# A change to a kernel

A Trainium2 kernel in raw Bass. Each change is traced through the code before it is run; then its result is given, and at the end why.

## The inputs

From the reference program:

~~~python
kernel_name = 'mk_adj_preln_d4_adj_r2_8f47ef'
~~~

The reference program's inputs, by name, type and shape:

~~~text
x: float32 [16, 512, 128]
adj: float32 [512, 512]
L0_gnn_W1: float32 [256, 128]
L0_gnn_b1: float32 [256]
L0_gnn_g1: float32 [256]
L0_gnn_be1: float32 [256]
L0_gnn_W2: float32 [128, 256]
L0_gnn_b2: float32 [128]
L0_gnn_g2: float32 [128]
L0_gnn_be2: float32 [128]
L1_gnn_Wg0: float32 [128, 128]
L1_gnn_bg0: float32 [128]
L1_gnn_Wg1: float32 [128, 128]
L1_gnn_bg1: float32 [128]
L1_gnn_Wih: float32 [4, 512, 128]
L1_gnn_Whh: float32 [4, 512, 128]
L1_gnn_bih: float32 [4, 512]
L1_gnn_bhh: float32 [4, 512]
L2_gnn_alpha_train: float32 [512]
L2_gnn_w: float32 [128, 128]
L2_gnn_d: float32 [128]
L2_gnn_fc_in_w: float32 [128, 128]
L2_gnn_fc_in_b: float32 [128]
L3_gnn_W1: float32 [128, 256]
L3_gnn_W2: float32 [256, 512]
L3_gnn_W3: float32 [512, 128]
~~~

## The kernel

This version passes the check below. Parts that the changes do not touch are left out, as marked.

~~~python
import numpy as np
def graph_stack_kernel(nc, d):
    import concourse.bass as bass
    from concourse import mybir
    from concourse.alu_op_type import AluOpType as ALU
    from contextlib import ExitStack, contextmanager
    from math import comb
    ACT = mybir.ActivationFunctionType
    AX = mybir.AxisListType
    f32, f32r = mybir.dt.float32, mybir.dt.float32r
    B, N, D = d["x"].shape
    P = 128
    NT = N // P
    C1 = d["L0_gnn_W1"].shape[0] // P
# ... lines 15 to 22 left out
    QUADS = B // 4
# ... lines 24 to 34 left out
    def as_f32(ap):
        return ap.bitcast(f32)
    def products(out, w, m, first, last):
        nc.tensor.matmul(out, w[0], m[0], start=first, stop=False)
        nc.tensor.matmul(out, w[0], m[1], start=False, stop=False)
        return nc.tensor.matmul(out, w[1], m[0], start=False, stop=last)
    with ExitStack() as top:
        def sb(ctx, name, shape, dt=f32, side=None):
            return ctx.enter_context(nc.sbuf_tensor(name, shape, dt, side=side))
        def sb2(ctx, name, shape, side=None):
            return sb(ctx, name + "_hi", shape, f32r, side), sb(ctx, name + "_lo", shape, f32r, side)
        in_stage = []
        windows = [sorted(nc.free_semaphores)[38 * n:38 * (n + 1)] for n in range(4)]
        def sem(ctx, name):
            in_stage.append(nc.alloc_semaphore(name=name, num=windows[0][len(in_stage)]))
            return in_stage[-1]
# ... lines 51 to 57 left out
        bank = [top.enter_context(nc.psum_tensor(f"bank{i}", [P, 512], f32)) for i in range(8)]
# ... lines 59 to 75 left out
        def col(name, i=0):
            a, n = rows[name]
            return vec[:, a + i:a + i + 1]
# ... lines 79 to 82 left out
        def wait_apart(eng, semaphore, value):
            eng.wait_ge(semaphore, value)
            for engine, passed in s_passed:
                if engine is eng:
                    eng.sem_inc(passed, 1)
# ... lines 88 to 107 left out
        def ln_std(act, ln, q):
            act.wait_ge(ln.mv_ready, q + 1)
            nc.scalar.activation(std[:], mv[:, :, :, 1], ACT.Sqrt, bias=eps_col[:]).then_inc(ln.std_ready, 1)
# ... lines 111 to 119 left out
        def ln_apply(act, ln, s, q, of=None):
# ... lines 121 to 123 left out
            for t in range(NT):
                last = nc.scalar.activation(XN[s][:, t], X[:, bass.ds(2 * of + s, 1), t].rearrange("p a f -> p (a f)"), ACT.Relu,
                                            bias=shift[:, s, t:t + 1], scale=rstd[:, s, t:t + 1])
            last.then_inc(ln.xn_ready[s], 1)
        def ln_split(eng, ln, s, q, used=None, used_at=None):
            if used is not None:
                eng.wait_ge(used, used_at)
            wait_apart(eng, ln.xn_ready[s], q + 1)
            eng.tensor_copy(HN[s][0][:], XN[s][:]).then_inc(ln.hi_ready[s], 1)
            eng.wait_ge(ln.hi_ready[s], q + 1)
            eng.tensor_tensor(HN[s][1][:], XN[s][:], as_f32(HN[s][0][:]), ALU.subtract).then_inc(ln.ready[s], 1)
# ... lines 135 to 138 left out
        def ln_first_stats(dve, ln):
            for s in range(2):
                dve.sem_inc(ln.ready[s], 1)
# ... lines 142 to 145 left out
        def ln_taken(eng, ln):
            if eng is nc.vector:
                counts = ((ln.stats_ready, 1), (ln.mv_ready, 1), (ln.rstd_ready, 2))
            elif eng is nc.scalar:
# ... lines 150 to 152 left out
            for semaphore, n in counts:
                eng.sem_inc(semaphore, n)
        def ln_split_all(pool, ln, used, per=1):
            ln_taken(pool, ln)
            ln_split(pool, ln, 0, 1, used, per)
            with pool.Fori(0, PAIRS - 2) as q:
# ... lines 159 to 161 left out
        def all_pairs(eng, pair):
            pair(0, True, 3)
            with eng.Fori(0, PAIRS - 4) as j:
# ... lines 165 to 167 left out
        def aggregate(out, h, matT):
            for m in range(NT):
                last = products(out, (h[0][:, m], h[1][:, m]), (matT[0][:, m], matT[1][:, m]), m == 0, m == NT - 1)
            return last
        lstm = top.enter_context(ExitStack())
        w_n = sb(lstm, "w_n", [P, D])
        fc_n = sb(lstm, "fc_n", [P, D])
        WihT = sb2(lstm, "WihT", [P, SKIPS, GATES * D])
        WhhT = sb2(lstm, "WhhT", [P, SKIPS - 1, GATES * D])
        l1 = lstm.enter_context(ExitStack())
# ... lines 178 to 188 stand in the diff
        bn = sb(l0, "bn", [P, C1 + 1, 2])
        bn_std = sb(l0, "bn_std", [P, C1 + 1])
        bn_rstd = sb(l0, "bn_rstd", [P, C1 + 1])
        bn_scale = sb(l0, "bn_scale", [P, C1 + 1])
        bn_shift = sb(l0, "bn_shift", [P, C1 + 1])
        l0a = l0.enter_context(ExitStack())
        AhT = sb2(l0a, "AhT", [P, NT, N])
        with stage() as c:
            A = H1[:, 0, 0:NT]
            wih = H1[:, 0, 4:4 + SKIPS].rearrange("p l (g k) -> p l g k", g=GATES)
            whh = H1[:, 0, 8:8 + SKIPS].rearrange("p l (g k) -> p l g k", g=GATES)
            vrows = sb(c, "vrows", [NVEC, P])
            bg0_row = sb(c, "bg0_row", [1, D])
            w1n = sb(c, "w1n", [P, C1, D])
            w2n = sb(c, "w2n", [P, C1 * P])
            wgn = sb(c, "wgn", [P, 2, D])
# ... lines 205 to 223 left out
            s_hi = sem(c, "weight_hi_ready")
            s_lo = sem(c, "weight_lo_ready")
            s_wg = sem(c, "gcn_weights_hi_ready")
# ... lines 227 to 234 left out
            s_AhT = sem(c, "scaled_adj_transposed")
            s_Ahhi = sem(c, "AhT_hi_ready")
            s_bc = sem(c, "broadcasts_ready")
# ... lines 238 to 244 stand in the diff
            block = c.enter_context(nc.Block())
            @block.sync
            def _(sp):
                def load_x(q):
                    return sp.dma_start(X[:, 4 * q:4 * q + 4], d["x"][4 * q:4 * q + 4].rearrange("b (t p) f -> p b t f", p=P))
                sp.dma_start(A, d["adj"].rearrange("(t p) n -> p t n", p=P)).then_inc(s_A, 16)
                load_x(0).then_inc(s_x0, 16)
                srcs = {"bih": d["L1_gnn_bih"], "bhh": d["L1_gnn_bhh"]}
                for name in ("bih", "bhh"):
                    a, n = rows[name]
                    sp.dma_start(vrows[a:a + n, :], srcs[name].rearrange("l (g p) -> (l g) p", p=P)).then_inc(s_vec, 16)
                for name, key in (("b1", "L0_gnn_b1"), ("g1", "L0_gnn_g1"), ("be1", "L0_gnn_be1"), ("b2", "L0_gnn_b2"),
                                  ("g2", "L0_gnn_g2"), ("be2", "L0_gnn_be2"), ("bg1", "L1_gnn_bg1"),
                                  ("d", "L2_gnn_d"), ("fcb", "L2_gnn_fc_in_b")):
                    a, n = rows[name]
                    sp.dma_start(vrows[a:a + n, :], d[key].rearrange("(r p) -> r p", p=P)).then_inc(s_vec, 16)
                sp.dma_start(wih, d["L1_gnn_Wih"].rearrange("l (g p) k -> p l g k", p=P)).then_inc(s_lw, 16)
                sp.dma_start(whh, d["L1_gnn_Whh"].rearrange("l (g p) k -> p l g k", p=P)).then_inc(s_lw, 16)
                for q in range(1, QUADS):
                    load_x(q).then_inc(s_x, 16)
                sp.dma_start(adj[:], d["adj"].rearrange("(t p) n -> p t n", p=P)).then_inc(s_x, 16)
                sp.dma_start(w_n[:], d["L2_gnn_w"]).then_inc(s_x, 16)
                sp.dma_start(fc_n[:], d["L2_gnn_fc_in_w"]).then_inc(s_x, 16)
            @block.scalar
            def _(act):
                act.dma_start(alpha_half[:], d["L2_gnn_alpha_train"].rearrange("(t p) -> p t", p=P), allow_slow_non_contiguous=True).then_inc(s_alpha, 16)
                act.dma_start(w1n[:], d["L0_gnn_W1"].rearrange("(c p) k -> p c k", p=P)).then_inc(s_w, 16)
                act.dma_start(w2n[:], d["L0_gnn_W2"]).then_inc(s_w, 16)
                act.dma_start(wgn[:, 0], d["L1_gnn_Wg0"]).then_inc(s_w, 16)
                act.dma_start(wgn[:, 1], d["L1_gnn_Wg1"]).then_inc(s_w, 16)
                act.dma_start(bg0_row[:], d["L1_gnn_bg0"].rearrange("(a n) -> a n", a=1)).then_inc(s_w, 16)
                act.wait_ge(s_alpha, 16)
                nc.scalar.activation(alpha_half[:], alpha_half[:], ACT.Sigmoid).then_inc(s_sig, 1)
                for u in range(NT):
                    act.wait_ge(s_AT, u + 1)
                    nc.scalar.activation(AT[0][:, u], bank[u][:], ACT.Copy).then_inc(s_AThi, 1)
# ... lines 281 to 287 stand in the diff
                    act.wait_ge(s_dinv, 1)
                    nc.scalar.activation(AhT[0][:, u], bank[u][:], ACT.Copy, scale=dinv[:, u:u + 1]).then_inc(s_Ahhi, 1)
                ln_std(act, ln, 0)
                for j, (tiles, dst) in enumerate(w_jobs):
                    if j in (2, 5):
                        ln_apply(act, ln, j // 3, 0)
                    act.wait_ge(s_tr, j + 1)
                    nc.scalar.activation(dst[0], bank[4 + j % W_BANKS][:, 0:P * len(tiles)], ACT.Copy).then_inc(s_hi, 1)
            @block.gpsimd
            def _(pool):
                nc.gpsimd.memset(ident[:], 0.0).then_inc(s_const, 1)
                nc.gpsimd.memset(ones[:], 1.0).then_inc(s_const, 1)
                nc.gpsimd.memset(eps_col[:], EPS).then_inc(s_const, 1)
                pool.wait_ge(s_const, 3)
                nc.gpsimd.affine_select(out=ident[:], in_=ident[:], compare_op=ALU.not_equal, fill=1.0, base=0,
                                        pattern=[[-1, P]], channel_multiplier=1).then_inc(s_const, 1)
                pool.wait_ge(s_sig, 1)
                nc.gpsimd.tensor_scalar(alpha_half[:], alpha_half[:], 0.5 * DT, None, ALU.mult).then_inc(s_sig, 1)
# ... lines 306 to 312 stand in the diff
            def _(pe):
                pe.wait_ge(s_const, 4)
                pe.wait_ge(s_A, 16)
# ... lines 316 to 320 left out
                nc.tensor.matmul(bank[4][:, 0:D], ones[0:1, :], bg0_row[:], start=True, stop=True)
# ... lines 322 to 336 left out
                for j, (tiles, dst) in enumerate(w_jobs):
                    if j == 3:
                        pe.wait_ge(s_vecs, 1)
                    if j >= W_BANKS:
                        pe.wait_ge(s_lo, j - W_BANKS + 1)
                    for i, tile in enumerate(tiles):
                        last = nc.tensor.transpose(bank[4 + j % W_BANKS][:, i * P:(i + 1) * P], tile, ident[:])
                    last.then_inc(s_tr, 1)
            @block.vector
            def _(dve):
# ... lines 347 to 349 left out
                nc.vector.tensor_reduce(rowsum[:], A, AX.X, ALU.add).then_inc(s_sum, 1)
# ... lines 351 to 354 left out
                nc.vector.tensor_reduce(diag[:], diag_blocks[:], AX.X, ALU.add).then_inc(s_sum, 1)
                for u in range(NT):
                    dve.wait_ge(s_AThi, u + 1)
                    nc.vector.tensor_reduce(colsum[:, u:u + 1], bank[u][:], AX.X, ALU.add).then_inc(s_sum, 1)
                dve.wait_ge(s_sum, 3 + NT)
                nc.vector.scalar_tensor_tensor(out=deg[:], in0=rowsum[:], scalar=1.0, in1=colsum[:],
                                               op0=ALU.add, op1=ALU.add).then_inc(s_sum, 1)
                dve.wait_ge(s_sum, 4 + NT)
                nc.vector.tensor_tensor(deg[:], deg[:], diag[:], ALU.subtract).then_inc(s_deg, 1)
                for u in range(NT):
                    dve.wait_ge(s_AThi, u + 1)
                    nc.vector.tensor_tensor(AT[1][:, u], bank[u][:], as_f32(AT[0][:, u]), ALU.subtract).then_inc(s_ATlo, 1)
                dve.wait_ge(s_dstd, 1)
                nc.vector.reciprocal(dinv[:], dstd[:]).then_inc(s_dinv, 1)
                for t in range(NT):
                    last = nc.vector.tensor_tensor(A[:, t, t * P:(t + 1) * P], A[:, t, t * P:(t + 1) * P], ident[:], ALU.add)
# ... lines 371 to 381 left out
                nc.vector.tensor_tensor(lstm_bias[:], vec[:, a:a + 4 * SKIPS], vec[:, b:b + 4 * SKIPS], ALU.add).then_inc(s_vecs, 1)
                dve.wait_ge(s_bc, 1)
                for t in range(NT):
                    last = nc.vector.tensor_scalar(bias_g0[:, t], bank[4][:, 0:D], rowsum[:, t:t + 1], None, ALU.mult)
                last.then_inc(s_bc, 1)
                nc.vector.tensor_scalar(bias_g1[:], bank[5][:], col("bg1"), None, ALU.mult).then_inc(s_bc, 1)
                for u in range(NT):
                    dve.wait_ge(s_Ahhi, u + 1)
                    nc.vector.scalar_tensor_tensor(out=AhT[1][:, u], in0=bank[u][:], scalar=dinv[:, u:u + 1],
                                                   in1=as_f32(AhT[0][:, u]), op0=ALU.mult, op1=ALU.subtract)
# ... lines 392 to 397 stand in the diff
                dve.wait_ge(s_x, 16 * (QUADS + 2))
        with stage() as c:
            AG = [sb2(c, f"AG{s}", [P, N]) for s in range(2)]
            ln = LN(c, "l0")
# ... lines 402 to 410 left out
            def _(pe):
                def agg(q, s):
                    pe.wait_ge(ln.ready[s], q + 2)
                    aggregate(bank[s][:], HN[s], AhT).then_inc(s_agg, 1)
                def pair(q, first, left):
                    for s in range(2):
                        b = 2 * q + s
                        pe.wait_ge(s_alo, b + 1)
                        for h in range(C1):
                            pe.wait_ge(s_h1, C1 * b + h + 1)
                            products(bank[2 + 2 * s + h][:], (W1T[0][:, h * P:(h + 1) * P], W1T[1][:, h * P:(h + 1) * P]),
                                     (AG[s][0][:], AG[s][1][:]), True, True).then_inc(s_w1, 1)
                        if left:
                            agg(q + 1, s)
                agg(0, 0)
                agg(0, 1)
                all_pairs(pe, pair)
            @block.scalar
            def _(act):
                def agg_hi(q, s):
                    act.wait_ge(s_agg, 2 * q + s + 1)
                    nc.scalar.activation(AG[s][0][:], bank[s][:], ACT.Copy).then_inc(s_ahi, 1)
                def h1(q, s):
                    b = 2 * q + s
                    for h in range(C1):
                        wait_apart(act, s_w1, C1 * b + h + 1)
                        out = H1[:, h, bass.ds(b, 1)].rearrange("p a n -> p (a n)")
                        nc.scalar.activation(out, bank[2 + 2 * s + h][:], ACT.Identity, bias=col("b1", h)).then_inc(s_h1, 1)
# ... lines 439 to 451 left out
                act.sem_inc(s_h1, FREE)
# ... lines 453 to 461 left out
            def _(pool):
                ln_split_all(pool, ln, s_agg)
            @block.vector
            def _(dve):
                def agg_lo(q, s):
                    dve.wait_ge(s_ahi, 2 * q + s + 1)
                    nc.vector.tensor_tensor(AG[s][1][:], bank[s][:], as_f32(AG[s][0][:]), ALU.subtract).then_inc(s_alo, 1)
                def h1_stats(q, s):
                    b = 2 * q + s
                    for h in range(C1):
                        dve.wait_ge(s_h1, FREE + C1 * b + h + 1)
                        nc.vector.bn_stats(st1[:, h, bass.ds(b, 1)].rearrange("p a k -> p (a k)"),
                                           H1[:, h, bass.ds(b, 1)].rearrange("p a n -> p (a n)"))
# ... lines 475 to 489 left out
                ln_stats(dve, ln, 2)
                agg_lo(0, 1)
                all_pairs(dve, pair)
# ... lines 493 to 510 stand in the diff
            @block.scalar
            def _(act):
                act.wait_ge(s_mv, 1)
                nc.scalar.activation(bn_std[:, 0:C1], bn[:, 0:C1, 1], ACT.Sqrt, bias=eps_col[:]).then_inc(s_std, 1)
                act.wait_ge(s_sc, 4)
# ... lines 516 to 544 stand in the diff
                    last = nc.vector.bn_aggr(bn[:, h], st1[:, h].rearrange("p b k -> p (b k)"))
                last.then_inc(s_mv, 1)
                dve.wait_ge(s_std, 1)
                nc.vector.reciprocal(bn_rstd[:, 0:C1], bn_std[:, 0:C1]).then_inc(s_sc, 1)
                dve.wait_ge(s_sc, 1)
                g, be = rows["g1"][0], rows["be1"][0]
                nc.vector.tensor_tensor(bn_scale[:, 0:C1], bn_rstd[:, 0:C1], vec[:, g:g + C1], ALU.mult).then_inc(s_sc, 1)
                dve.wait_ge(s_sc, 2)
# ... lines 553 to 600 stand in the diff
            s_mv = sem(c, "bn2_mv_ready")
            s_std = sem(c, "bn2_std_ready")
            s_sc = sem(c, "bn2_scale_ready")
            s_y = sem(c, "bn2_applied")
# ... lines 605 to 609 left out
            def _(act):
                act.wait_ge(s_mv, 1)
                nc.scalar.activation(bn_std[:, C1:C1 + 1], bn[:, C1, 1:2], ACT.Sqrt, bias=eps_col[:]).then_inc(s_std, 1)
                act.wait_ge(s_sc, 4)
                def normed(i):
                    for s in range(4):
                        b = 4 * i + s
                        wait_apart(act, s_t, b + 1)
                        nc.scalar.activation(Y2[s][:], H1[:, 0, bass.ds(b, 1)].rearrange("p a n -> p (a n)"), ACT.Identity,
                                             bias=bn_shift[:, C1:C1 + 1], scale=bn_scale[:, C1:C1 + 1]).then_inc(s_y, 1)
                with act.Fori(0, QUADS - 1) as i:
                    normed(i)
                ln_std(act, ln, 0)
                normed(QUADS - 1)
                ln_apply(act, ln, 0, 0)
                ln_apply(act, ln, 1, 0)
            @block.tensor
            def _(pe):
                pe.sem_inc(s_t, 4)
                with pe.Fori(0, QUADS) as i:
                    for s in range(4):
                        b = 4 * i + s
                        pe.wait_ge(s_y, b + 1)
                        pe.wait_ge(s_x, b + 1)
                        for t in range(NT):
                            last = nc.tensor.transpose(bank[s][:, t * P:(t + 1) * P], Y2[s][:, t * P:(t + 1) * P], ident[:])
                        last.then_inc(s_t, 1)
            @block.vector
            def _(dve):
                dve.sem_inc(s_x, 4)
                nc.vector.bn_aggr(bn[:, C1], st2[:].rearrange("p b k -> p (b k)")).then_inc(s_mv, 1)
# ... lines 641 to 643 left out
                nc.vector.tensor_tensor(bn_scale[:, C1:C1 + 1], bn_rstd[:, C1:C1 + 1], col("g2"), ALU.mult).then_inc(s_sc, 1)
# ... lines 645 to 647 left out
                nc.vector.tensor_tensor(bn_shift[:, C1:C1 + 1], col("be2"), bn_shift[:, C1:C1 + 1], ALU.subtract).then_inc(s_sc, 1)
                def add(i):
                    for s in range(4):
                        b = 4 * i + s
                        dve.wait_ge(s_t, 4 + b + 1)
                        xb = X[:, bass.ds(b, 1)].rearrange("p a t f -> p (a t f)")
                        nc.vector.tensor_tensor(xb, bank[s][:], xb, ALU.add).then_inc(s_x, 1)
                add(0)
                dve.wait_ge(s_x, 4 + 2)
                ln_first_stats(dve, ln)
                add(1)
                ln_rstd(dve, ln, 0)
                with dve.Fori(0, QUADS - 2) as i:
                    add(i + 2)
                ln_first_split(dve, ln)
        l0.close()
        l2 = top.enter_context(ExitStack())
        H = sb(l2, "H", [P, B, N], side="right")
        Z1 = sb2(l2, "Z1", [P, 4, NT, D], side="right")
        Pn = adj
        Pns = tuple(part[:].rearrange("p a t f -> p a (t f)") for part in Z1)
        with stage() as c:
# ... lines 670 to 672 left out
            AG = [sb2(c, f"AG1_{s}", [P, N]) for s in range(2)]
            T1 = [sb(c, f"T1_{s}", [P, NT, D]) for s in range(2)]
            G1 = [sb2(c, f"G1_{s}", [P, NT, D]) for s in range(2)]
            AG2 = [sb2(c, f"AG2_{s}", [P, N]) for s in range(2)]
            T2 = [sb(c, f"T2_{s}", [P, N]) for s in range(2)]
            ln = LN(c, "l1")
            s_a1 = sem(c, "l1_first_aggregated")
# ... lines 680 to 685 stand in the diff
            s_a2 = sem(c, "l1_second_aggregated")
            s_a2hi = sem(c, "l1_second_agg_hi_ready")
            s_a2lo = sem(c, "l1_second_agg_lo_ready")
            s_g1 = sem(c, "l1_wg1_done")
            s_t2 = sem(c, "l1_second_sum_ready")
# ... lines 691 to 693 left out
            def _(pe):
                def agg1(q, s):
                    pe.wait_ge(ln.ready[s], q + 2)
                    aggregate(bank[s][:], HN[s], AT).then_inc(s_a1, 1)
                def wg0(q, s):
# ... lines 699 to 713 stand in the diff
                        wg1(q - 1, 1)
                    if left:
                        agg1(q + 1, 0)
# ... lines 717 to 727 left out
            def _(act):
                def agg1_hi(q, s):
                    act.wait_ge(s_a1, 2 * q + s + 1)
                    nc.scalar.activation(AG[s][0][:], bank[s][:], ACT.Copy).then_inc(s_a1hi, 1)
                def h1_hi(q, s):
                    act.wait_ge(s_t1, 2 * q + s + 1)
                    nc.scalar.activation(G1[s][0][:], T1[s][:], ACT.Relu).then_inc(s_h1hi, 1)
                def agg2_hi(q, s):
                    act.wait_ge(s_a2, 2 * q + s + 1)
                    nc.scalar.activation(AG2[s][0][:], bank[4 + s][:], ACT.Copy).then_inc(s_a2hi, 1)
                def H_out(q, s):
                    b = 2 * q + s
                    wait_apart(act, s_t2, 2 + b + 1)
                    nc.scalar.activation(H[:, bass.ds(b, 1)].rearrange("p a n -> p (a n)"), T2[s][:], ACT.Relu).then_inc(s_H, 1)
# ... lines 742 to 760 left out
                act.sem_inc(s_H, 2)
# ... lines 762 to 772 left out
            def _(pool):
                ln_split_all(pool, ln, s_a1)
                for t in range(NT):
                    nc.gpsimd.tensor_scalar(Pn[:, t], adj[:, t], alpha_half[:, t:t + 1], None, ALU.mult).then_inc(s_Pn, 1)
                    nc.gpsimd.tensor_scalar(Pdiag[:, t], ident[:], diag_col[:, t:t + 1], None, ALU.mult).then_inc(s_Pn, 1)
                for t in range(NT):
                    blk = Pn[:, t, t * P:(t + 1) * P]
                    pool.wait_ge(s_Pn, 2 * t + 2)
                    nc.gpsimd.tensor_tensor(blk, blk, Pdiag[:, t], ALU.add).then_inc(s_Pn, 1)
                for t in range(NT):
                    pool.wait_ge(s_Pn, 2 * NT + t + 1)
                    nc.gpsimd.tensor_copy(Pns[0][:, t], Pn[:, t]).then_inc(s_Pnhi, 1)
                for t in range(NT):
                    pool.wait_ge(s_Pnhi, t + 1)
                    nc.gpsimd.tensor_tensor(Pns[1][:, t], Pn[:, t], as_f32(Pns[0][:, t]), ALU.subtract)
            @block.vector
            def _(dve):
                def agg1_lo(q, s):
# ... lines 791 to 799 stand in the diff
                                                   op0=ALU.max, op1=ALU.subtract).then_inc(s_h1lo, 1)
                def agg2_lo(q, s):
                    dve.wait_ge(s_a2hi, 2 * q + s + 1)
                    nc.vector.tensor_tensor(AG2[s][1][:], bank[4 + s][:], as_f32(AG2[s][0][:]), ALU.subtract).then_inc(s_a2lo, 1)
# ... lines 804 to 810 stand in the diff
                        t2(q - 1, 0)
                    t1(q, 0)
                    if not first:
# ... lines 814 to 826 left out
                dve.sem_inc(s_t2, 2)
# ... lines 828 to 836 left out
        class Span:
            def __init__(self, p, before):
                self.p = p
                self.W = N // p
# ... lines 841 to 857 left out
            def columns(self, h, i, t, s):
                p = self.p
                return h[:, bass.ds((2 * i + s) * self.CB, self.CB), t:t + (self.W - 1) * p + 1:p]
# ... lines 861 to 883 left out
        with stage() as c:
# ... lines 885 to 923 left out
            def _(pool):
                def split_x(w, i, t, s):
                    n = w.done(i, t)
                    hi, lo = (w.view(part) for part in slot(w, i, t, s))
# ... lines 928 to 936 left out
                    nc.gpsimd.tensor_copy(hi, x).then_inc(s_xhi[s], 1)
                    pool.wait_ge(s_xhi[s], n + 1)
                    nc.gpsimd.tensor_tensor(lo, x, as_f32(hi), ALU.subtract).then_inc(s_x[s], 1)
# ... lines 940 to 970 left out
            def _(pe):
# ... lines 972 to 986 left out
                def beside_p1(k):
# ... lines 988 to 990 left out
                    elif k == 2:
                        pe.wait_ge(s_PTlo, 3)
                        nc.tensor.transpose(bank[1][:, 0:D], w_n[:], ident[:]).then_inc(s_wt, 1)
# ... lines 994 to 1031 left out
            def _(act):
                def gate_out(w, i, t, s, n, g):
                    act.wait_ge(s_mm[s], w.gates(i, t) + n + 1)
                    out = gate_g[s] if g == G_ else bank[4 * s + g]
                    nc.scalar.activation(out[:, 0:w.CC], bank[4 * s + g][:, 0:w.CC], ACT.Tanh if g == G_ else ACT.Sigmoid,
                                         bias=lstm_bias[:, 4 * (w.p - 1) + g:4 * (w.p - 1) + g + 1]).then_inc(s_gate[s], 1)
# ... lines 1038 to 1049 left out
                for s in range(2):
                    act.sem_inc(s_gate[s], 4)
# ... lines 1052 to 1055 left out
            def _(dve):
                def new_cell(w, i, t, s):
# ... lines 1058 to 1062 left out
                    else:
# ... lines 1064 to 1068 left out
                        nc.vector.tensor_tensor(c_, i_, c_, ALU.add).then_inc(s_cell[s], 1)
# ... lines 1070 to 1074 left out
                def split_h(w, i, t, s):
                    if t < w.p - 1:
# ... lines 1077 to 1079 left out
                        nc.vector.tensor_tensor(hs[s][1][:, 0:w.CC], bank[4 * s + O_][:, 0:w.CC], as_f32(hs[s][0][:, 0:w.CC]),
                                                ALU.subtract).then_inc(s_h[s], 1)
# ... lines 1082 to 1096 left out
                def split_PT(u):
# ... lines 1098 to 1100 left out
                    nc.vector.tensor_tensor(PT[1][:, u], bank[1 + 4 * (u % 2)][:], as_f32(PT[0][:, u]), ALU.subtract).then_inc(s_PTlo, 1)
                def chain_copy(i):
                    dve.wait_ge(s_chain, i + 1)
                    n = 3 if i < STEPS else 2
                    nc.vector.tensor_copy(C[:, STEPS - i, 0:n].rearrange("p c d -> p (c d)"), fill_bank(i)[:, 0:n * D]).then_inc(s_Q, 1)
                def beside_p1(k):
                    if k < 2:
                        split_PT(2 + k)
                    elif k == 3:
                        dve.wait_ge(s_wt, 1)
                        dve.wait_ge(s_wts, 1)
                        nc.vector.tensor_copy(wT[:], bank[1][:, 0:D]).then_inc(s_wts, 1)
                        nc.vector.tensor_scalar(wTd[:], bank[1][:, 0:D], d_col[:], DT, ALU.mult, ALU.mult).then_inc(s_wts, 1)
                    elif 4 <= k <= 4 + STEPS:
                        chain_copy(k - 4)
                    elif k == 5 + STEPS:
                        nc.vector.tensor_reduce(p1[:], Pn[:], AX.X, ALU.add).then_inc(s_p1, 1)
# ... lines 1118 to 1123 left out
                nc.vector.tensor_scalar(d_col[:], col("d"), 0.0, 1.0, ALU.max, ALU.min).then_inc(s_wts, 1)
# ... lines 1125 to 1135 left out
        with stage() as c:
# ... lines 1137 to 1153 left out
            s_y = sem(c, "l2_y_done")
# ... lines 1155 to 1162 left out
            s_t1 = sem(c, "l2_z1_sum_ready")
# ... lines 1164 to 1173 left out
            def _(sp):
                sp.dma_start(adj[:], d["adj"].rearrange("(t p) n -> p t n", p=P)).then_inc(s_adj, 16)
                sp.wait_ge(s_adj, 16)
            @block.tensor
            def _(pe):
# ... lines 1179 to 1200 left out
                def y(q, s):
# ... lines 1202 to 1204 left out
                    last.then_inc(s_y, 1)
                    aggregate(bank[3 * s + 1][:], HN[s], PT).then_inc(s_y, 1)
                    aggregate(bank[3 * s + 2][:], HN[s], P2T).then_inc(s_y, 1)
                def w(q, s, begins=None):
                    b = 2 * q + s
                    pe.wait_ge(s_ylo, KB * b + KB)
                    for t in range(NT):
                        cols = slice(t * P, (t + 1) * P)
# ... lines 1213 to 1226 left out
                def quad(g, more):
# ... lines 1228 to 1236 left out
                    for t in range(NT):
                        if t >= 2:
                            pe.wait_ge(s_t1, NT * g + t - 1)
# ... lines 1240 to 1265 left out
            def _(act):
                def y_hi(q, s):
                    for k in range(KB):
                        act.wait_ge(s_y, KB * (2 * q + s) + k + 1)
                        if k == 0 and (not isinstance(q, int) or q > 0):
                            act.wait_ge(s_w, NT * (2 * q + s - 1))
                        nc.scalar.activation(Y[s][k][0][:], bank[3 * s + k][:], ACT.Copy).then_inc(s_yhi, 1)
                def z_hi(q, s, h):
                    act.wait_ge(s_we, 2 + NT * (2 * q + s) + NT)
                    nc.scalar.activation(Z[0][:, 2 * h + s], WF[:, KI - 1, 2 * h + s], ACT.Copy).then_inc(s_zhi, 1)
                def quad(g, more):
# ... lines 1277 to 1291 left out
                    for t in range(NT):
                        act.wait_ge(s_t1, NT * g + t + 1)
                        nc.scalar.activation(Z1[0][:, :, t], WF[:, 1, :, t], ACT.Copy).then_inc(s_z1hi, 1)
# ... lines 1295 to 1297 left out
                nc.scalar.activation(Ms[0][:], M_and_R[:, :, :, 0], ACT.Copy).then_inc(s_mhi, 1)
                ln_std(act, ln, 0)
                for n in range(2 * NT):
                    act.wait_ge(s_pow, n + 1)
                    m, u = power(n)
                    nc.scalar.activation(m[0][:, u], bank[POW_BANKS[n % len(POW_BANKS)]][:], ACT.Copy).then_inc(s_powhi, 1)
# ... lines 1304 to 1315 left out
            def _(pool):
                def residual(g, j):
                    pool.wait_ge(s_we, 2 + NT * (4 * g + j) + NT)
                    nc.gpsimd.tensor_tensor(WF[:, 0, j].rearrange("p t f -> p (t f)"), WF[:, 0, j].rearrange("p t f -> p (t f)"),
                                            X[:, bass.ds(4 * g + j, 1)].rearrange("p a t f -> p (a t f)"), ALU.add).then_inc(s_wx, 1)
                def quad(g, more):
                    for h in range(2):
                        q = 2 * g + h
                        ln_split(pool, ln, 1, q + 1, s_y, KB * (2 * q + 2))
                        if h == 0 or more:
                            ln_split(pool, ln, 0, q + 2, s_y, KB * (2 * q + 3))
                        residual(g, 2 * h)
                        residual(g, 2 * h + 1)
                ln_split(pool, ln, 0, 0)
                ln_split(pool, ln, 1, 0)
                ln_split(pool, ln, 0, 1, s_y, KB)
                with pool.Fori(0, QUADS - 1) as g:
                    quad(g, True)
                quad(QUADS - 1, False)
            @block.vector
            def _(dve):
                def y_lo(q, s):
                    for k in range(KB):
                        dve.wait_ge(s_yhi, KB * (2 * q + s) + k + 1)
                        nc.vector.tensor_tensor(Y[s][k][1][:], bank[3 * s + k][:], as_f32(Y[s][k][0][:]), ALU.subtract).then_inc(s_ylo, 1)
                def w_out(q, s, h):
                    j = 2 * h + s
                    for t in range(NT):
                        dve.wait_ge(s_w, NT * (2 * q + s) + t + 1)
                        nc.vector.tensor_tensor(WF[:, :, j, t], bank[6 + t % 2][:, 0:KI * D].rearrange("p (i f) -> p i f", i=KI),
                                                bias_w[:, t], ALU.add).then_inc(s_we, 1)
                def z_lo(g, j):
                    dve.wait_ge(s_zhi, 4 * g + j + 1)
                    nc.vector.tensor_tensor(Z[1][:, j], WF[:, KI - 1, j], as_f32(Z[0][:, j]), ALU.subtract).then_inc(s_z, 1)
                def quad(g, more):
# ... lines 1351 to 1367 left out
                    for t in range(NT):
                        dve.wait_ge(s_r1, NT * g + t + 1)
                        nc.vector.tensor_tensor(WF[:, 1, :, t], bank[6 + t % 2][:].rearrange("p (b f) -> p b f", b=4), WF[:, 1, :, t],
                                                ALU.add).then_inc(s_t1, 1)
                        dve.wait_ge(s_z1hi, NT * g + t + 1)
                        nc.vector.tensor_tensor(Z1[1][:, :, t], WF[:, 1, :, t], as_f32(Z1[0][:, :, t]), ALU.subtract).then_inc(s_z1, 1)
# ... lines 1374 to 1376 left out
                    for t in range(NT):
                        dve.wait_ge(s_r2, NT * g + t + 1)
                        nc.vector.tensor_tensor(X[:, bass.ds(4 * g, 4), t], bank[6 + t % 2][:].rearrange("p (b f) -> p b f", b=4),
                                                WF[:, 0, :, t], ALU.add).then_inc(s_xo, 1)
                def add_x(b):
                    dve.wait_ge(s_ht, b + 1)
                    xb = X[:, b].rearrange("p t f -> p (t f)")
                    nc.vector.tensor_tensor(xb, bank[H_BANKS[b % len(H_BANKS)]][:], xb, ALU.add).then_inc(s_hx, 1)
# ... lines 1385 to 1439 left out
        with stage() as c:
# ... lines 1441 to 1448 left out
            s_hi = sem(c, "l3_matrix_hi_ready")
            block = c.enter_context(nc.Block())
            @block.sync
            def _(sp):
                sp.dma_start(w1f[:], d["L3_gnn_W1"]).then_inc(s_w, 16)
                sp.dma_start(w2f[:], d["L3_gnn_W2"].rearrange("(t p) n -> p t n", p=P)).then_inc(s_w, 16)
                sp.dma_start(w3f[:], d["L3_gnn_W3"].rearrange("(t p) n -> p t n", p=P)).then_inc(s_w, 16)
            @block.tensor
            def _(pe):
                pe.wait_ge(s_sq, NT)
                for u in range(NT):
                    for t in range(NT):
                        last = nc.tensor.transpose(bank[u][:, t * P:(t + 1) * P], A3[:, t, u * P:(u + 1) * P], ident[:])
                    last.then_inc(s_T, 1)
            @block.gpsimd
            def _(pool):
                for t in range(NT - 1, NT):
                    nc.gpsimd.tensor_tensor(A3[:, t], adj[:, t], adj[:, t], ALU.mult).then_inc(s_sq, 1)
            @block.scalar
            def _(act):
                for u in range(NT):
                    act.wait_ge(s_T, u + 1)
                    nc.scalar.activation(WqT[0][:, u], bank[u][:], ACT.Copy).then_inc(s_hi, 1)
                act.wait_ge(s_w, 48)
                nc.scalar.activation(W1s[0][:], w1f[:], ACT.Copy).then_inc(s_whi, 1)
                nc.scalar.activation(W2s[0][:], w2f[:], ACT.Copy).then_inc(s_whi, 1)
                nc.scalar.activation(W3s[0][:], w3f[:], ACT.Copy).then_inc(s_whi, 1)
            @block.vector
            def _(dve):
                for t in range(NT - 1):
                    nc.vector.tensor_tensor(A3[:, t], adj[:, t], adj[:, t], ALU.mult).then_inc(s_sq, 1)
                for u in range(NT):
                    dve.wait_ge(s_hi, u + 1)
                    nc.vector.tensor_tensor(WqT[1][:, u], bank[u][:], as_f32(WqT[0][:, u]), ALU.subtract)
                dve.wait_ge(s_whi, 3)
                nc.vector.tensor_tensor(W1s[1][:], w1f[:], as_f32(W1s[0][:]), ALU.subtract)
                nc.vector.tensor_tensor(W2s[1][:], w2f[:], as_f32(W2s[0][:]), ALU.subtract)
                nc.vector.tensor_tensor(W3s[1][:], w3f[:], as_f32(W3s[0][:]), ALU.subtract)
        with stage() as c:
# ... lines 1488 to 1522 left out
            def _(pe):
# ... lines 1524 to 1602 left out
            def _(act):
# ... lines 1604 to 1666 left out
            def _(pool):
                ln_split_all(pool, ln, s_u1)
            @block.vector
            def _(dve):
# ... lines 1671 to 1733 left out
            def _(sp):
                with sp.Fori(0, QUADS) as g:
                    for t in range(NT):
                        sp.wait_ge(s_fo, 1 + NT * g + t + 1)
                        sp.dma_start(d["out"][bass.ds(4 * g, 4), t * P:(t + 1) * P, :].rearrange("b p f -> p b f"),
                                     X[:, bass.ds(4 * g, 4), t]).then_inc(s_out, 16)
                sp.wait_ge(s_out, 16 * NT * QUADS)
# ... lines 1741 to 1754 left out
~~~

## The check

Each version is built for the chip and then run in the instruction-level simulator with its race detector on. The run must end, and the outputs must be finite and agree with the reference within bounds. A version can fail by a data race, a semaphore race, a deadlock, NaN or inf, wrong values, a read of memory that it has not written, or a refusal by the build. The simulator fills memory that was never written with NaN and refuses most reads of bytes that still belong to an earlier tile.

## Change 1, to the kernel above

~~~diff
--- before.py
+++ after.py
@@ -178,11 +178,11 @@
         AT = sb2(l1, "AT", [P, NT, N])
         bias_g0 = sb(l1, "bias_g0", [P, NT, D])
         bias_g1 = sb(l1, "bias_g1", [P, N])
-        Wg0 = sb2(l1, "Wg0", [P, D])
+        Wg0 = sb(l1, "Wg0_hi_lo", [P, 2, D], f32r)
         Wg1 = sb2(l1, "Wg1", [P, D])
         l0 = l1.enter_context(ExitStack())
         W1T = sb2(l0, "W1T", [P, C1 * P])
-        W2T = sb2(l0, "W2T", [P, C1, D])
+        W2T = sb(l0, "W2T", [P, C1, D])
         H1 = sb(l0, "H1", [P, C1, B, N])
         st1 = sb(l0, "st1", [P, C1, B, 6])
         st2 = sb(l0, "st2", [P, B, 6])
@@ -238,7 +238,7 @@
             s_alpha = sem(c, "alpha_loaded")
             s_sig = sem(c, "alpha_sigmoid_ready")
             w_jobs = [([w1n[:, 0], w1n[:, 1]], (W1T[0][:], W1T[1][:])),
-                      ([w2n[:, 0:P], w2n[:, P:2 * P]], (W2T[0][:].rearrange("p c d -> p (c d)"), W2T[1][:].rearrange("p c d -> p (c d)")))]
+                      ([w2n[:, 0:P], w2n[:, P:2 * P]], (W2T[:].rearrange("p c d -> p (c d)"), None))]
             w_jobs += [([wih[:, l, g] for g in range(GATES)], (WihT[0][:, l], WihT[1][:, l])) for l in range(SKIPS)]
             w_jobs += [([whh[:, l, g] for g in range(GATES)], (WhhT[0][:, l - 1], WhhT[1][:, l - 1])) for l in range(1, SKIPS)]
             W_BANKS = 4
@@ -281,7 +281,7 @@
                 act.wait_ge(s_deg, 1)
                 nc.scalar.activation(dstd[:], deg[:], ACT.Sqrt).then_inc(s_dstd, 1)
                 act.wait_ge(s_w, 80)
-                nc.scalar.activation(Wg0[0][:], wgn[:, 0], ACT.Copy).then_inc(s_wg, 1)
+                nc.scalar.activation(Wg0[:, 0], wgn[:, 0], ACT.Copy).then_inc(s_wg, 1)
                 nc.scalar.activation(Wg1[0][:], wgn[:, 1], ACT.Copy).then_inc(s_wg, 1)
                 for u in range(NT):
                     act.wait_ge(s_AhT, u + 1)
@@ -306,7 +306,7 @@
                 pool.wait_ge(s_sig, 2)
                 nc.gpsimd.tensor_scalar(diag_col[:], alpha_half[:], -1.0, 1.0 - DT, ALU.mult, ALU.add)
                 pool.wait_ge(s_wg, 2)
-                nc.gpsimd.tensor_tensor(Wg0[1][:], wgn[:, 0], as_f32(Wg0[0][:]), ALU.subtract)
+                nc.gpsimd.tensor_tensor(Wg0[:, 1], wgn[:, 0], as_f32(Wg0[:, 0]), ALU.subtract)
                 nc.gpsimd.tensor_tensor(Wg1[1][:], wgn[:, 1], as_f32(Wg1[0][:]), ALU.subtract)
                 ln_split(nc.gpsimd, ln, 0, 0)
             @block.tensor
@@ -392,6 +392,9 @@
                 ln_rstd(dve, ln, 0)
                 for j, (tiles, dst) in enumerate(w_jobs):
                     dve.wait_ge(s_hi, j + 1)
+                    if dst[1] is None:
+                        dve.sem_inc(s_lo, 1)
+                        continue
                     nc.vector.tensor_tensor(dst[1], bank[4 + j % W_BANKS][:, 0:P * len(tiles)], as_f32(dst[0]),
                                             ALU.subtract).then_inc(s_lo, 1)
                 ln_split(nc.vector, ln, 1, 0)
@@ -493,18 +496,10 @@
         l0a.close()
         with stage() as c:
             Y1 = [sb(c, f"Y1_{s}", [P, C1, N]) for s in range(4)]
-            Y1s = [sb2(c, f"Y1s_{s}", [P, C1, N]) for s in range(2)]
-            DVE_COLS = C1 * N // 2
-            def low_part(eng, s, cols):
-                y, hi, lo = (v.rearrange("p c n -> p (c n)") for v in (Y1[s][:], as_f32(Y1s[s % 2][0][:]), Y1s[s % 2][1][:]))
-                return eng.tensor_tensor(lo[:, cols], y[:, cols], hi[:, cols], ALU.subtract)
             s_mv = sem(c, "bn1_mv_ready")
             s_std = sem(c, "bn1_std_ready")
             s_sc = sem(c, "bn1_scale_ready")
             s_y = sem(c, "bn1_applied")
-            s_hi = sem(c, "bn1_hi_ready")
-            s_lo = sem(c, "bn1_lo_ready")
-            s_lo1 = sem(c, "bn1_lo_second_ready")
             s_w2 = sem(c, "w2_done")
             s_o = sem(c, "out2_ready")
             block = c.enter_context(nc.Block())
@@ -516,29 +511,15 @@
                 def bn1(g, s, ahead=True):
                     b = 4 * g + s
                     if ahead:
-                        act.wait_ge(s_lo, b - 3)
-                        wait_apart(act, s_lo1, b - 3)
+                        wait_apart(act, s_w2, b - 3)
                     for h in range(C1):
                         nc.scalar.activation(Y1[s][:, h], H1[:, h, bass.ds(b, 1)].rearrange("p a n -> p (a n)"), ACT.Relu,
                                              bias=bn_shift[:, h:h + 1], scale=bn_scale[:, h:h + 1]).then_inc(s_y, 1)
-                def out2(g, s):
-                    b = 4 * g + s
-                    wait_apart(act, s_w2, b + 1)
-                    nc.scalar.activation(H1[:, 0, bass.ds(b, 1)].rearrange("p a n -> p (a n)"), bank[s][:], ACT.Identity,
-                                         bias=col("b2")).then_inc(s_o, 1)
-                act.sem_inc(s_o, 4)
-                bn1(0, 0, ahead=False)
-                bn1(0, 1, ahead=False)
-                bn1(0, 2, ahead=False)
-                out2(0, 0)
-                bn1(0, 3, ahead=False)
-                out2(0, 1)
+                for s in range(4):
+                    bn1(0, s, ahead=False)
                 with act.Fori(0, QUADS - 1) as g:
                     for s in range(4):
                         bn1(g + 1, s)
-                        out2(g + s // 2, (s + 2) % 4)
-                out2(QUADS - 1, 2)
-                out2(QUADS - 1, 3)
             @block.vector
             def _(dve):
                 for h in range(C1):
@@ -553,48 +534,26 @@
                 nc.vector.tensor_tensor(bn_shift[:, 0:C1], bn[:, 0:C1, 0], bn_scale[:, 0:C1], ALU.mult).then_inc(s_sc, 1)
                 dve.wait_ge(s_sc, 3)
                 nc.vector.tensor_tensor(bn_shift[:, 0:C1], vec[:, be:be + C1], bn_shift[:, 0:C1], ALU.subtract).then_inc(s_sc, 1)
-                def split(g, s, ahead=True):
+                def out2(g, s):
                     b = 4 * g + s
-                    dve.wait_ge(s_y, C1 * b + C1)
-                    if ahead:
-                        dve.wait_ge(s_w2, b - 1)
-                    nc.vector.tensor_copy(Y1s[s % 2][0][:], Y1[s][:]).then_inc(s_hi, 1)
-                    dve.wait_ge(s_hi, b + 1)
-                    low_part(nc.vector, s, slice(0, DVE_COLS)).then_inc(s_lo, 1)
-                def out2_stats(g, s):
-                    b = 4 * g + s
+                    out = H1[:, 0, bass.ds(b, 1)].rearrange("p a n -> p (a n)")
+                    dve.wait_ge(s_w2, b + 1)
+                    nc.vector.tensor_scalar(out, bank[s][:], col("b2"), None, ALU.add).then_inc(s_o, 1)
                     dve.wait_ge(s_o, 4 + b + 1)
-                    nc.vector.bn_stats(st2[:, bass.ds(b, 1)].rearrange("p a k -> p (a k)"),
-                                       H1[:, 0, bass.ds(b, 1)].rearrange("p a n -> p (a n)"))
-                split(0, 0, ahead=False)
-                split(0, 1, ahead=False)
-                split(0, 2)
-                out2_stats(0, 0)
-                split(0, 3)
-                out2_stats(0, 1)
-                with dve.Fori(0, QUADS - 1) as g:
+                    nc.vector.bn_stats(st2[:, bass.ds(b, 1)].rearrange("p a k -> p (a k)"), out)
+                dve.sem_inc(s_o, 4)
+                with dve.Fori(0, QUADS) as g:
                     for s in range(4):
-                        split(g + 1, s)
-                        out2_stats(g + s // 2, (s + 2) % 4)
-                out2_stats(QUADS - 1, 2)
-                out2_stats(QUADS - 1, 3)
-            @block.gpsimd
-            def _(pool):
-                with pool.Fori(0, QUADS) as g:
-                    for s in range(4):
-                        pool.wait_ge(s_hi, 4 * g + s + 1)
-                        low_part(nc.gpsimd, s, slice(DVE_COLS, C1 * N)).then_inc(s_lo1, 1)
+                        out2(g, s)
             @block.tensor
             def _(pe):
                 with pe.Fori(0, QUADS) as g:
                     for s in range(4):
                         b = 4 * g + s
-                        pe.wait_ge(s_lo, b + 1)
-                        pe.wait_ge(s_lo1, b + 1)
                         pe.wait_ge(s_o, b + 1)
                         for h in range(C1):
-                            last = products(bank[s][:], (W2T[0][:, h], W2T[1][:, h]), (Y1s[s % 2][0][:, h], Y1s[s % 2][1][:, h]),
-                                            h == 0, h == C1 - 1)
+                            pe.wait_ge(s_y, C1 * b + h + 1)
+                            last = nc.tensor.matmul(bank[s][:], W2T[:, h], Y1[s][:, h], start=(h == 0), stop=(h == C1 - 1))
                         last.then_inc(s_w2, 1)
         with stage() as c:
             Y2 = [sb(c, f"Y2_{s}", [P, N]) for s in range(4)]
@@ -680,6 +639,9 @@
             s_a1hi = sem(c, "l1_first_agg_hi_ready")
             s_a1lo = sem(c, "l1_first_agg_lo_ready")
             s_g0 = sem(c, "l1_wg0_done")
+            T0 = sb(c, "T0", [P, NT, D])
+            G0_BANK = ((2, 3), (6, 7))
+            s_t0 = sem(c, "l1_first_part_ready")
             s_t1 = sem(c, "l1_first_sum_ready")
             s_h1hi = sem(c, "l1_h1_hi_ready")
             s_h1lo = sem(c, "l1_h1_lo_ready")
@@ -699,15 +661,18 @@
                     pe.wait_ge(s_a1lo, 2 * q + s + 1)
                     for t in range(NT):
                         cols = slice(t * P, (t + 1) * P)
-                        last = products(bank[2 + s][:, cols], (AG[s][0][:, cols], AG[s][1][:, cols]), (Wg0[0][:], Wg0[1][:]), True, True)
-                    last.then_inc(s_g0, 1)
+                        out = bank[G0_BANK[s][t // 2]][:, (t % 2) * 2 * D:(t % 2 + 1) * 2 * D]
+                        nc.tensor.matmul(out, AG[s][0][:, cols], Wg0[:].rearrange("p a d -> p (a d)"), start=True, stop=False)
+                        last = nc.tensor.matmul(out[:, 0:D], AG[s][1][:, cols], Wg0[:, 0], start=False, stop=True)
+                        if t % 2 == 1:
+                            last.then_inc(s_g0, 1)
                 def agg2(q, s):
                     pe.wait_ge(s_h1lo, 2 * q + s + 1)
+                    pe.wait_ge(s_t2, 2 * q + s + 1)
                     aggregate(bank[4 + s][:], G1[s], AT).then_inc(s_a2, 1)
                 def wg1(q, s):
                     pe.wait_ge(s_a2lo, 2 * q + s + 1)
-                    pe.wait_ge(s_t2, 2 * q + s + 1)
-                    products(bank[6 + s][:], (Wg1[0][:], Wg1[1][:]), (AG2[s][0][:], AG2[s][1][:]), True, True).then_inc(s_g1, 1)
+                    products(bank[4 + s][:], (Wg1[0][:], Wg1[1][:]), (AG2[s][0][:], AG2[s][1][:]), True, True).then_inc(s_g1, 1)
                 def pair(q, first, left):
                     wg0(q, 0)
                     if not first:
@@ -791,9 +756,17 @@
                     dve.wait_ge(s_a1hi, 2 * q + s + 1)
                     nc.vector.tensor_tensor(AG[s][1][:], bank[s][:], as_f32(AG[s][0][:]), ALU.subtract).then_inc(s_a1lo, 1)
                 def t1(q, s):
-                    dve.wait_ge(s_g0, 2 * q + s + 1)
-                    nc.vector.tensor_tensor(T1[s][:].rearrange("p t f -> p (t f)"), bank[2 + s][:],
-                                            bias_g0[:].rearrange("p t f -> p (t f)"), ALU.add).then_inc(s_t1, 1)
+                    for half in range(2):
+                        ts = slice(2 * half, 2 * half + 2)
+                        parts = bank[G0_BANK[s][half]][:].rearrange("p (t a f) -> p t a f", t=2, a=2)
+                        dve.wait_ge(s_g0, 2 * (2 * q + s) + half + 1)
+                        nc.vector.tensor_tensor(T0[:, ts], parts[:, :, 0], bias_g0[:, ts], ALU.add).then_inc(s_t0, 1)
+                    for half in range(2):
+                        ts = slice(2 * half, 2 * half + 2)
+                        parts = bank[G0_BANK[s][half]][:].rearrange("p (t a f) -> p t a f", t=2, a=2)
+                        dve.wait_ge(s_t0, 2 * (2 * q + s) + half + 1)
+                        last = nc.vector.tensor_tensor(T1[s][:, ts], parts[:, :, 1], T0[:, ts], ALU.add)
+                    last.then_inc(s_t1, 1)
                 def h1_lo(q, s):
                     dve.wait_ge(s_h1hi, 2 * q + s + 1)
                     nc.vector.scalar_tensor_tensor(out=G1[s][1][:], in0=T1[s][:], scalar=0.0, in1=as_f32(G1[s][0][:]),
@@ -804,7 +777,7 @@
                 def t2(q, s):
                     dve.wait_ge(s_g1, 2 * q + s + 1)
                     dve.wait_ge(s_H, 2 * q + s + 1)
-                    nc.vector.tensor_tensor(T2[s][:], bank[6 + s][:], bias_g1[:], ALU.add).then_inc(s_t2, 1)
+                    nc.vector.tensor_tensor(T2[s][:], bank[4 + s][:], bias_g1[:], ALU.add).then_inc(s_t2, 1)
                 def pair(q, first, left):
                     if not first:
                         agg2_lo(q - 1, 1)
~~~

### Trace

1. The hunks, in order.
 - Allocation: `Wg0` becomes one `[P, 2, D]` f32r tensor. `W2T` becomes one f32 tensor.
 - `w_jobs[1]` gets destination `(W2T, None)`.
 - ACT and Pool write `Wg0[:, 0]` and `Wg0[:, 1]`.
 - DVE's `w_jobs` loop replaces job 1's subtraction by `dve.sem_inc(s_lo, 1)`.
 - BN1 stage: `Y1s`, `s_hi`, `s_lo`, `s_lo1`, the Pool block and the splits go. PE multiplies in fp32, and `out2` moves from ACT to DVE.
 - L1 stage: adds `T0`, `G0_BANK` and `s_t0`. `wg0` uses banks 2, 3 and 6, 7. `wg1` moves into bank 4+s. The `s_t2` wait moves to `agg2`.
 - DVE `t1` becomes four additions, and `t2` reads bank 4+s.

2. `Wg0` writers and readers. ACT writes `Wg0[:, 0]` and raises `s_wg`. Pool waits `s_wg` at 2, then writes `Wg0[:, 1]`. Both lie in SBUF and keep the f32r type, and the total size is unchanged. The reader is in a later stage, and the old pair was handed over at the same place.

3. `W2T` writer and reader. ACT's job 1 copies `bank[5][:, 0:256]` into `W2T`, flattened to 256 columns. PE reads `W2T[:, h]` with `Y1[s][:, h]`, fp32 on both sides, into 512 fp32 columns, which is one bank. The product W2·Y1 is whole, so no low part is missed.

4. BN1 counts, with C1 = 2.
 - ACT's first trips b = 0..3 wait for nothing and raise `s_y` to 8.
 - PE at b = 0 waits `s_o >= 1`, met by `dve.sem_inc(s_o, 4)`, then `s_y >= 1` and `>= 2`.
 - DVE waits `s_w2 >= 1`, writes H1, raises `s_o` to 5, and waits for 5 before `bn_stats`.
 - PE at b = 4 waits `s_o >= 5`, so bank 0 has been read by DVE.
 - ACT at b = 4 waits `s_w2 >= 1`, so `Y1[0]` is free. For the last sample b = B-1 it waits for the count B-4, reached when sample B-5, which last used that slot, is done.
 
 The initial increment of 4 is issued before any `out2` is in flight, so it cannot stand in for one.

5. Can DVE's write of `H1[:, 0, b]` meet ACT's read of it? `s_w2 >= b + 1` follows PE's waits on `s_y` up to 2b+2, and ACT raised those on completing both reads. The wait chain covers it. Removing the Pool block removes only waits on low parts that no longer exist.

6. `wg0` arithmetic, D = 128. For t = 0 the first matmul writes bank 2 columns 0:256 with `start=True`, giving hi·hi and hi·lo. The second adds lo·hi on 0:128. For t = 1, `start=True` clears the bank's written bits but not its data, as the Trainium skill's PSUM page states, and columns 0:256 are already finished. No later accumulation returns to them. Tiles 2 and 3 use bank 3. Columns 128:256 get no `stop=True`, and that page says the last flag has no observable effect on hardware.

7. `t1` counts. `s_g0` rises by 2 per sample. For q = 0, s = 1, the waits are 3 and 4, and `s_t0` waits are also 3 and 4. T0 halves are written before the matching waits. The next sample's T0 write is ordered behind the old reads by `s_t1`, for which ACT's `h1_hi` waits, and by `s_h1hi`, for which DVE's `h1_lo` waits before the next `t1`. T1 is parts 0, plus bias, plus parts 1, the same sum as before. T0 adds 2 KiB, and the total cannot be formed from the printed lines.

8. Shared bank 4+s. `agg2(0, 0)` waits `s_t2 >= 1`, met by the initial 2. `agg2(1, 0)` waits 3, which is `t2(0, 0)`. `wg1` overwrites after `s_a2lo`, and that subtraction itself waited on ACT's `s_a2hi`, so both readers are done. Could the moved wait deadlock? Printed DVE order has `t2(q - 1, 0)` before `t1(q, 0)`, and PE prints `wg1(q - 1, 1)` inside pair q. The position of `t2(q - 1, 1)` is left out. Nothing printed makes a cycle.

9. The added increment on DVE and its neighbours. Job 0 issues `tensor_tensor(W1T[1], bank[4][:, 0:256], ...)` with `.then_inc(s_lo, 1)`, which fires on completion. DVE then waits `s_hi >= 2`, which is ACT's job 1, and does `dve.sem_inc(s_lo, 1)`. Does anything between these hold the bare increment until job 0's subtraction has ended? `s_hi` is raised by ACT and says nothing of DVE. No wait on `s_lo` stands on DVE.

10. The Trainium skill's PSUM page says that a sequencer-only semaphore instruction waits only for earlier instructions to be dispatched, not completed. So job 1's increment can bring `s_lo` to 1 while job 0's subtraction still reads bank 4.

11. Who uses that value? PE's job 4 has `if j >= W_BANKS: pe.wait_ge(s_lo, j - W_BANKS + 1)`, that is `s_lo >= 1`, then transposes into `bank[4 + 0]`. Jobs number at least 2 plus the `wih` and `whh` lists; with SKIPS of 3 or 4 that is 7 or 9, so job 4 exists. Before the change each value of `s_lo` came from DVE engine instructions completing in order, so 1 meant job 0. Now 1 can come from either increment. Job 5's wait for 2 still needs both. The other `sem_inc` lines printed on counters shared with engine increments precede them, as with `s_o` and `s_x`, so they do not have this form.

12. Weighing. BN1 and the L1 bank moves close on their counts. The `s_lo` wait for 1 can be met by two increments that nothing orders, and the PE write to bank 4 behind it relies on job 0's. The forecast is a semaphore race there, ahead of the possible bank 4 conflict that follows from it. The remaining doubt is whether the detector treats same-engine increments as ordered.

Verdict before the run: it fails with a semaphore race (chance of passing: 36 in 100).

### Result

The version failed with a semaphore race.

~~~text
SemaphoreRace: PE (I-230) waits for semaphore $122 weight_lo_ready >= 1, which can be met by DVE (I-342) (incremented it to 1) and also by DVE (I-344) (incremented it to 2): on hardware the wait may pass after either.
~~~

## Trying a fix

Steps 9 to 11 found this fault. I-342 is job 0's subtraction, raising `weight_lo_ready` to 1; I-344 is job 1's bare increment, raising it to 2; I-230 is PE's wait for job 4. DVE must see `s_lo >= j` before the bare increment.

~~~diff
--- before.py
+++ after.py
@@ -394,4 +394,5 @@
                     dve.wait_ge(s_hi, j + 1)
                     if dst[1] is None:
+                        dve.wait_ge(s_lo, j)
                         dve.sem_inc(s_lo, 1)
                         continue
~~~

At j = 1 DVE waits for 1, which only job 0's completed subtraction supplies, so the increment to 2 is ordered after the one PE's wait counts. Job 0 needs nothing from job 1, so no cycle arises, and all totals stay the same. The increment on `s_o` precedes its engine increments and needs no cure. The doubt is a hidden fault: the L1 bank moves, partly omitted orders, or the added `T0` space. Chance of passing: 86 in 100.

The patched version passed the check.

The run confirms that the wait clears the reported race and that no other fault shows; the patched version was not run on a chip. The patch cures the fault and keeps the whole change. It gives up issuing job 1's increment and DVE's later work while job 0's subtraction still runs. "DVE must see `s_lo >= j`" is too strong: PE's job 4 could instead wait for 2, which needs both increments (not run).

## Why change 1 failed

The deciding rule is in the Trainium skill's PSUM page: a sequencer-only instruction waits for earlier ones to be dispatched, not completed. Before the change every increment of `s_lo` came from a DVE engine instruction, and the strict FIFO of that engine kept them in job order.

On a chip the early increment would let PE write bank 4 during DVE's read: a collision or wrong low parts are possible (not run).

The trace in hindsight. The forecast was right. Steps 9 to 11 decided it, and they hold. The result settles the doubt in step 12: the detector does not treat a sequencer increment as ordered behind an engine increment on the same engine unless a wait that covers the engine increment, or an explicit drain, stands between them. Step 7 left the space total open and step 8 left the place of `t2(q - 1, 1)` open, both on left-out lines; the patched version keeps those lines, so neither was a fault for this check. No second fault was named beyond the bank 4 conflict that follows from the race, and the added wait removes it.

To carry over. When a bare `sem_inc` stands behind an engine instruction's completion increment on the same semaphore, check whether an earlier engine instruction on that queue can still be running, and which wait could pass on the bare increment instead.
